# A change to a kernel

A Trainium2 kernel in raw Bass. Each change is traced through the code before it is run; then its result is given, and at the end why.

## The inputs

The reference program's inputs, by name, type and shape:

~~~text
dense_ctx: float32 [2048, 16]
ids: int32 [2048, 40]
tbl_0: float32 [1000, 32]
tbl_1: float32 [1250, 32]
tbl_2: float32 [1000, 32]
tbl_3: float32 [12500, 32]
tbl_4: float32 [1000, 32]
tbl_5: float32 [125000, 32]
tbl_6: float32 [12500, 32]
tbl_7: float32 [1000, 32]
tbl_8: float32 [1000, 32]
tbl_9: float32 [12500, 32]
tbl_10: float32 [12500, 32]
tbl_11: float32 [1000, 32]
tbl_12: float32 [125000, 32]
tbl_13: float32 [1000, 32]
tbl_14: float32 [125000, 32]
tbl_15: float32 [1250, 32]
tbl_16: float32 [125000, 32]
tbl_17: float32 [1250, 32]
tbl_18: float32 [1000, 32]
tbl_19: float32 [1250, 32]
tbl_20: float32 [1000, 32]
tbl_21: float32 [125000, 32]
tbl_22: float32 [125000, 32]
tbl_23: float32 [1000, 32]
tbl_24: float32 [12500, 32]
tbl_25: float32 [125000, 32]
tbl_26: float32 [1000, 32]
tbl_27: float32 [12500, 32]
tbl_28: float32 [1250, 32]
tbl_29: float32 [12500, 32]
tbl_30: float32 [1250, 32]
tbl_31: float32 [1000, 32]
tbl_32: float32 [1000, 32]
tbl_33: float32 [1000, 32]
tbl_34: float32 [1000, 32]
tbl_35: float32 [1250, 32]
tbl_36: float32 [1000, 32]
tbl_37: float32 [1250, 32]
tbl_38: float32 [1000, 32]
tbl_39: float32 [1250, 32]
W_top1: float32 [796, 512]
b_top1: float32 [512]
W_top2: float32 [512, 256]
b_top2: float32 [256]
W_top3: float32 [256, 1]
L0_rec_W: float32 [780, 32, 32]
~~~

## The kernel

This version passes the check below.

~~~python
from contextlib import ExitStack
import numpy as np
import concourse.bass as bass
from concourse import mybir
F32 = mybir.dt.float32
BF16 = mybir.dt.bfloat16
I32 = mybir.dt.int32
I16 = mybir.dt.int16
ACT = mybir.ActivationFunctionType
ALU = mybir.AluOpType
PART = 128
BATCH, FIELDS, EMB, DENSE = 2048, 40, 32, 16
HID1, HID2 = 512, 256
CHUNK = 512
CHUNKS = BATCH // CHUNK
Q = PART // EMB
GROUPS = FIELDS // Q
GATHERS = CHUNK // EMB
PAIRS = FIELDS * (FIELDS - 1) // 2
PER_KT = EMB // Q
DENSE_ROW = Q * (PER_KT - 1)
M1, M2 = HID1 // PART, HID2 // PART
def plan_quads():
    def inside(g, rs):
        others = [q for q in range(Q) if q not in rs]
        return [(r, (g, g, tuple(sorted(rs[at + 1:] + others)))) for at, r in enumerate(rs)]
    def packed(a, b, c, d):
        a, b, c, d = inside(a, [0, 1, 2]), inside(b, [3, 0, 1]), inside(c, [2, 3, 0]), inside(d, [1, 2, 3])
        return [dict(a + b[:1]), dict(b[1:] + c[:2]), dict(c[2:] + d)]
    quads = []
    for g in range(1, GROUPS):
        quads += [{r: (g, c, tuple(range(Q))) for r in range(Q)} for c in range(g)]
        if g == 1:
            a, b = inside(0, [0, 1, 2]), inside(1, [2, 3, 0])
            quads += [dict(a[:2] + b[:2]), dict(a[2:] + b[2:])]
        elif (g - 1) % Q == 0:
            quads += packed(*range(g - Q + 1, g + 1))
    return quads
QUAD = plan_quads()
QUADS = len(QUAD)
TOTAL = CHUNKS * QUADS
KT = -(-QUADS // PER_KT)
assert QUADS % PER_KT < PER_KT and sum(len(qs) for quad in QUAD for _, _, qs in quad.values()) == PAIRS
def groups_of(n):
    return {g for entry in QUAD[n].values() for g in entry[:2]}
def first_quad(g):
    return next(n for n in range(QUADS) if g in groups_of(n))
def last_quad(g):
    return [n for n in range(QUADS) if g in groups_of(n)][-1]
def halves_of(n):
    halves = []
    for half in range(2):
        there = [(r, QUAD[n][r][1]) for r in (2 * half, 2 * half + 1) if r in QUAD[n]]
        if len(there) == 2 and there[0][1] == there[1][1]:
            halves.append([(there[0][1], there[0][0], there[1][0])])
        else:
            halves.append([(c, r, r) for r, c in there])
    assert all(halves)
    return halves
ROW_SLOTS, ET_SLOTS, PROD_SLOTS = 6, 13, 3
PAIR_BANKS = 3
TRANSPOSE_AHEAD = 2
LOADS = [(0, 3), (3, 10), (10, 21), (21, 36), (36, QUADS)]
SPLITS = [(0, 0), (0, 1), (1, 0), (1, 1), (2, 0), (2, 1)]
ROUNDS = [(0, 0), (0, 1), (1, 0), (1, 1), (2, 0), (2, 1)]
LAYERS = [(KT, M1), (M1, M2), (M2, 1)]
MLP_OUTS = M1 + M2 + 1
MLP_STEPS = [(layer_, m_, k_) for layer_, (ins_, outs_) in enumerate(LAYERS)
             for m_ in range(outs_) for k_ in range(ins_)]
def mlp_out(layer, m):
    return sum(outs for _, outs in LAYERS[:layer]) + m
HOT_ROWS = 1000
HOT_FIELDS = [0, 2, 4, 7, 8, 11, 13, 18, 20, 23, 26, 31]
PERM = HOT_FIELDS + [f for f in range(FIELDS) if f not in HOT_FIELDS]
HOT_GROUPS = len(HOT_FIELDS) // Q
HOT_COUNT = (3, 3, 2, 2)
HOTS = [(t, g) for t in range(CHUNKS) for g in range(HOT_COUNT[t])]
GATHERED = [(t, g) for t in range(CHUNKS) for g in range(HOT_COUNT[t], GROUPS)]
UNITS, PARTS_OF = 8, 3
HOT_SLOTS = 4
def batches(steps):
    tiles = {}
    for step in steps:
        tiles.setdefault(step[1:4], []).append(step)
    cut = []
    for tile in tiles.values():
        starts = list(range(0, len(tile) - 1, 2))
        cut += [tile[a:b] for a, b in zip(starts, starts[1:] + [len(tile)])]
    return cut
def plan_sides():
    sides = {at: [] for at in range(0, TOTAL, 2)}
    for u in range(UNITS):
        if u >= HOT_SLOTS:
            sides[0].append(("hot", 2, u))
    for t in range(CHUNKS):
        mlp = [("mlp", t - 1) + step for step in MLP_STEPS] if t > 0 else []
        ahead = [[[("hot", h, u)] for u in range(UNITS)] for h, (t_, _) in enumerate(HOTS) if t_ == t + 1]
        first = LAYERS[0][0] * LAYERS[0][1]
        work = batches(mlp[:first]) + sum(ahead[:1], []) + batches(mlp[first:]) + sum(ahead[1:], [])
        costs = [sum(SIDE_COST[item[0]] for item in block) for block in work]
        a, b = (t * QUADS + n for n in SIDE_QUADS[t > 0])
        cycles = [at for at in sides if a <= at < b]
        done = 0
        for cycle, at in enumerate(cycles):
            share = sum(costs) * (cycle + 1) / len(cycles)
            while done < len(work) and sum(costs[:done]) + costs[done] / 2 <= share:
                if sides[at] and work[done][0][0] == "mlp":
                    break
                sides[at] += work[done]
                done += 1
        assert done == len(work)
    return sides
SIDE_COST = {"mlp": 0.9, "hot": 0.82}
SIDE_QUADS = [(8, QUADS - 1), (3, QUADS - 1)]
SIDES = plan_sides()
def use_of(item):
    return ("hot", item[1]) if item[0] == "hot" else ("mlp", item[1], mlp_out(item[2], item[3]))
USES = list(dict.fromkeys([("hot", 0), ("hot", 1)] + [use_of(item) for at in SIDES for item in SIDES[at]]))
USE_BEFORE = dict(zip(USES[1:], USES))
FIRST_UNIT = {item[1]: at for at, items in SIDES.items() for item in items if item[0] == "hot" and item[2] == 0}
SHORTENED_AT = {at - 4: h for h, at in FIRST_UNIT.items() if h > 2}
assert len(SHORTENED_AT) == len(HOTS) - 3 and min(SHORTENED_AT) >= 0
def wait(engine, semaphore, count):
    if count > 0:
        engine.wait_ge(semaphore, count)
def hots_until(t, g):
    return sum(h <= (t, g) for h in HOTS)
def gathered_until(t, g):
    return sum(h <= (t, g) for h in GATHERED)
def first_of_sum(kt, r):
    return next(n for n in range(kt * PER_KT, QUADS) if r in QUAD[n])
def last_of_sum(kt, r):
    return [n for n in range(kt * PER_KT, min((kt + 1) * PER_KT, QUADS)) if r in QUAD[n]][-1]
SIGNALS = [at for at in range(TOTAL)
           if at % 2 == 0 or at % QUADS % PER_KT == PER_KT - 1 or at % QUADS == QUADS - 1]
def summed_by(at):
    return next(k for k, signal in enumerate(SIGNALS) if signal >= at) + 1
def build(nc, ids, bases, table, hot_ids, hot_table, dense, wt, w1, b1, w2, b2, w3, out):
    ctx = ExitStack()
    with ctx:
        def sb(name, shape, dt=F32):
            return ctx.enter_context(nc.sbuf_tensor(name, shape, dt))
        def sem(name):
            return ctx.enter_context(nc.semaphore(name))
        weights = sb("weights", [PART, QUADS, PART])
        rows = sb("rows", [PART, ROW_SLOTS, CHUNK])
        eT = sb("eT", [PART, ET_SLOTS, CHUNK])
        prods = sb("prods", [PART, PROD_SLOTS, Q, CHUNK])
        zs = sb("zs", [PART, 2, KT, CHUNK])
        h1s = sb("h1s", [PART, M1, CHUNK])
        h2s = sb("h2s", [PART, M2, CHUNK])
        y_row = sb("y_row", [1, CHUNK])
        w1s = sb("w1s", [PART, KT, HID1])
        w2s = sb("w2s", [PART, M1, HID2])
        w3s = sb("w3s", [PART, M2])
        b1s = sb("b1s", [PART, M1])
        b2s = sb("b2s", [PART, M2])
        idx = sb("idx", [PART, GROUPS, CHUNKS, GATHERS], I32)
        base = sb("base", [PART, GROUPS], I32)
        dense_s = sb("dense_s", [DENSE, CHUNK])
        ids32 = sb("ids32", [PART, Q, CHUNK], I32)
        ids16 = sb("ids16", [PART, 2, Q, CHUNK], I16)
        code = sb("code", [PART, UNITS], I32)
        hot = sb("hot", [PART, HOT_SLOTS, Q, CHUNK], BF16)
        parts = sb("parts", [PART, HOT_GROUPS, PARTS_OF, Q * UNITS * EMB], BF16)
        select = sb("select", [PART, EMB + DENSE_ROW])
        place = sb("place", [DENSE, Q, EMB])
        tps = ctx.enter_context(nc.psum_tensor("tps", [PART, PAIR_BANKS, 2, CHUNK], F32))
        zps = ctx.enter_context(nc.psum_tensor("zps", [PART, CHUNK], F32))
        mlp_ps = ctx.enter_context(nc.psum_tensor("mlp_ps", [PART, CHUNK], F32))
        spare = zs[:, :, :, :].rearrange("p a k c -> p (a k c)")
        group_cols = Q * UNITS * EMB
        raw_parts = [spare[:, g * group_cols:(g + 1) * group_cols] for g in range(HOT_GROUPS)]
        spare_ids = spare[:, HOT_GROUPS * group_cols:HOT_GROUPS * group_cols + Q * CHUNK].bitcast(I32)
        wide_ids = [spare_ids if h == 1 else ids32[:, :, :].rearrange("p q c -> p (q c)") for h in range(len(HOTS))]
        between_banks = [mlp_ps[:, :]] * MLP_OUTS
        last_banks = [mlp_ps[:, :]] + [tps[:, at // 2, at % 2, :] for at in range(MLP_OUTS - 1)]
        ids_loaded = sem("ids_loaded")
        ids_based = sem("ids_based")
        rows_gathered = [sem(f"rows_gathered{s}") for s in range(ROW_SLOTS)]
        w_loaded = [sem(f"w_loaded{s}") for s in range(len(LOADS))]
        hot_ids_loaded = [sem(f"hot_ids_loaded{s}") for s in range(2)]
        hot_table_loaded = [sem(f"hot_table_loaded{g}") for g in range(HOT_GROUPS)]
        ids_short = sem("ids_short")
        rounded = sem("rounded")
        remainder = sem("remainder")
        hot_made = sem("hot_made")
        hot_used = sem("hot_used")
        hot_drained = sem("hot_drained")
        code_built = sem("code_built")
        consts_built = sem("consts_built")
        place_built = sem("place_built")
        mlp_loaded = sem("mlp_loaded")
        dense_loaded = sem("dense_loaded")
        transposed = sem("transposed")
        t_filled = sem("t_filled")
        multiplied = sem("multiplied")
        reduced = sem("reduced")
        z_drained = sem("z_drained")
        mlp_filled = sem("mlp_filled")
        mlp_drained = sem("mlp_drained")
        y_stored = sem("y_stored")
        gather_order = list(dict.fromkeys(g for _, g in GATHERED))
        def based_at(g):
            return gather_order.index(g) + 1
        def slot_free(engine, k):
            if k >= ET_SLOTS:
                t, g = divmod(k - ET_SLOTS, GROUPS)
                engine.wait_ge(multiplied, 2 * (t * QUADS + last_quad(g) + 1))
        def groups_there(engine, t, n):
            for g in sorted(groups_of(n)):
                if first_quad(g) == n and g < HOT_COUNT[t]:
                    engine.wait_ge(hot_drained, hots_until(t, g))
                elif first_quad(g) == n:
                    engine.wait_ge(transposed, gathered_until(t, g))
        block = ctx.enter_context(nc.Block())
        @block.sync
        def _(sp):
            def load_ids(h):
                t, g = HOTS[h]
                src = hot_ids[g, t].partition_broadcast(PART)
                sp.dma_start(wide_ids[h], src).then_inc(hot_ids_loaded[h % 2], 16)
            def load_dense(t):
                if t > 0:
                    sp.wait_ge(reduced, summed_by((t - 1) * QUADS + PER_KT * (KT - 1)))
                sp.dma_start(dense_s[:, :], dense[:, t * CHUNK:(t + 1) * CHUNK]).then_inc(dense_loaded, 16)
            def load_weights(a, b):
                for (from_, to), loaded in list(zip(LOADS, w_loaded))[a:b]:
                    sp.dma_start(weights[:, from_:to, :], wt[:, from_:to, :]).then_inc(loaded, 16)
            def load_table(g):
                sp.dma_start(raw_parts[g], hot_table[:, g]).then_inc(hot_table_loaded[g], 16)
            sp.dma_start(idx[:], ids).then_inc(ids_loaded, 16)
            sp.dma_start(base[:], bases).then_inc(ids_loaded, 16)
            load_table(0)
            load_ids(0)
            load_table(1)
            load_ids(1)
            load_weights(0, 1)
            load_table(2)
            load_weights(1, 2)
            for t in range(CHUNKS):
                for h in range(2, len(HOTS)):
                    if max(0, HOTS[h][0] - 1) == t:
                        if h == 2:
                            sp.wait_ge(hot_made, UNITS)
                        else:
                            sp.wait_ge(ids_short, h)
                        load_ids(h)
                    if h == 2 and t == 0:
                        load_weights(2, len(LOADS))
                load_dense(t)
        @block.gpsimd
        def _(pool):
            pool.iota(code[:, :], pattern=[[1, UNITS]], base=0, channel_multiplier=UNITS).then_inc(code_built, 1)
            pool.memset(place[:, :, :], 0.0).then_inc(place_built, 1)
            pool.wait_ge(place_built, 1)
            pool.affine_select(out=place[:, :, DENSE_ROW:], in_=place[:, :, DENSE_ROW:], compare_op=ALU.not_equal,
                               fill=1.0, base=0, pattern=[[-Q, Q], [-1, Q]],
                               channel_multiplier=1).then_inc(place_built, 1)
            for k, (t, g) in enumerate(GATHERED):
                wait(pool, ids_based, based_at(g))
                wait(pool, transposed, k - ROW_SLOTS + 1)
                for m in range(GATHERS):
                    pool.indirect_dma_start(
                        rows[:, k % ROW_SLOTS, m * EMB:(m + 1) * EMB], None, table,
                        bass.IndirectOffsetOnAxis(ap=idx[:, g, t, m:m + 1], axis=0),
                    ).then_inc(rows_gathered[k % ROW_SLOTS], 16)
        @block.scalar
        def _(act):
            def split_at(g, part):
                return SPLITS.index((g, part)) + 1
            def drain_z(t, kt):
                act.wait_ge(reduced, summed_by(t * QUADS + min((kt + 1) * PER_KT, QUADS) - 1))
                act.activation(zs[:, t % 2, kt, :], zps[:, :], ACT.Copy).then_inc(z_drained, 1)
            def drain_mlp(t, banks, layer, m):
                out_tile = mlp_out(layer, m)
                act.wait_ge(mlp_filled, t * MLP_OUTS + out_tile + 1)
                if layer < 2:
                    dst, bias = [(h1s, b1s), (h2s, b2s)][layer]
                    act.activation(dst[:, m, :], banks[out_tile], ACT.Relu,
                                   bias=bias[:, m:m + 1]).then_inc(mlp_drained, 1)
                else:
                    wait(act, y_stored, t * 16)
                    act.activation(y_row[:, :], banks[out_tile][0:1, :], ACT.Copy).then_inc(mlp_drained, 1)
                    act.wait_ge(mlp_drained, t * MLP_OUTS + MLP_OUTS)
                    act.dma_start(out[0:1, t * CHUNK:(t + 1) * CHUNK], y_row[:, :]).then_inc(y_stored, 16)
            def shorten(h):
                act.wait_ge(hot_ids_loaded[h % 2], 16 * (h // 2 + 1))
                wait(act, hot_made, (h - 1) * UNITS)
                act.activation(ids16[:, h % 2].rearrange("p q c -> p (q c)"), wide_ids[h],
                               ACT.Copy).then_inc(ids_short, 1)
            def round_part(g, part):
                if part == 0:
                    act.wait_ge(hot_table_loaded[g], 16)
                else:
                    act.wait_ge(remainder, split_at(g, part - 1))
                act.activation(parts[:, g, part, :], raw_parts[g], ACT.Copy).then_inc(rounded, 1)
            def drain_hot(h):
                t, g = HOTS[h]
                act.wait_ge(hot_used, (h + 1) * UNITS)
                slot_free(act, t * GROUPS + g)
                act.activation(eT[:, (t * GROUPS + g) % ET_SLOTS, :], mlp_ps[:, :], ACT.Copy).then_inc(hot_drained, 1)
            round_part(0, 0)
            round_part(0, 1)
            shorten(0)
            round_part(1, 0)
            shorten(1)
            round_part(1, 1)
            for dst, src in ((w1s, w1), (w2s, w2), (w3s, w3), (b1s, b1), (b2s, b2)):
                act.dma_start(dst[:], src).then_inc(mlp_loaded, 16)
            drain_hot(0)
            round_part(2, 0)
            shorten(2)
            drain_hot(1)
            round_part(2, 1)
            act.wait_ge(remainder, HOT_GROUPS * (PARTS_OF - 1))
            for at in range(0, TOTAL, 2):
                if at in SHORTENED_AT:
                    shorten(SHORTENED_AT[at])
                if at == QUADS // 2 * 2:
                    act.wait_ge(mlp_loaded, 16 * 5)
                for kind, *step in SIDES[at]:
                    if kind == "mlp":
                        t, layer, m, k = step
                        if k == LAYERS[layer][0] - 1:
                            drain_mlp(t, between_banks, layer, m)
                for summed in (at - 1, at):
                    if summed >= 0 and (summed % QUADS == QUADS - 1 or summed % QUADS % PER_KT == PER_KT - 1):
                        drain_z(summed // QUADS, summed % QUADS // PER_KT)
                for kind, *step in SIDES[at]:
                    if kind == "hot":
                        h, u = step
                        if u == UNITS - 1:
                            drain_hot(h)
            drain_z(CHUNKS - 1, KT - 1)
            for layer, (_, outs) in enumerate(LAYERS):
                for m in range(outs):
                    drain_mlp(CHUNKS - 1, last_banks, layer, m)
            act.wait_ge(y_stored, 16 * CHUNKS)
        @block.vector
        def _(dve):
            def rest(g, part):
                dve.wait_ge(rounded, ROUNDS.index((g, part)) + 1)
                if part == 1:
                    dve.wait_ge(remainder, SPLITS.index((g, 0)) + 1)
                dst = raw_parts[g] if part == 0 else parts[:, g, 2, :]
                dve.tensor_tensor(dst, raw_parts[g], parts[:, g, part, :], ALU.subtract).then_inc(remainder, 1)
            def make_unit(h, u):
                short = h > 0 or u >= 2
                if h == 0 and u == 0:
                    dve.wait_ge(hot_ids_loaded[0], 16)
                    dve.wait_ge(code_built, 1)
                elif u == (2 if h == 0 else 0):
                    dve.wait_ge(ids_short, h + 1)
                wait(dve, hot_used, h * UNITS + u - HOT_SLOTS + 1)
                dve.tensor_scalar(hot[:, (h * UNITS + u) % HOT_SLOTS], ids16[:, h % 2] if short else ids32[:, :, :],
                                  code[:, u:u + 1], None, ALU.is_equal).then_inc(hot_made, 1)
            def make_units_of(at):
                for kind, *step in SIDES[at]:
                    if kind == "hot":
                        make_unit(*step)
            def transpose(k):
                t, g = GATHERED[k]
                dve.wait_ge(rows_gathered[k % ROW_SLOTS], (k // ROW_SLOTS + 1) * (16 * GATHERS))
                slot_free(dve, t * GROUPS + g)
                dve.transpose(eT[:, (t * GROUPS + g) % ET_SLOTS, :], rows[:, k % ROW_SLOTS, :]).then_inc(transposed, 1)
            dve.wait_ge(ids_loaded, 32)
            for g in gather_order:
                group = idx[:, g].rearrange("p t m -> p (t m)")
                dve.tensor_tensor(group, group, base[:, g:g + 1].to_broadcast([PART, CHUNKS * GATHERS]),
                                  ALU.add).then_inc(ids_based, 1)
            dve.memset(select[:, :], 0.0).then_inc(consts_built, 1)
            dve.wait_ge(consts_built, 1)
            for q in range(Q):
                dve.memset(select[EMB * q:EMB * (q + 1), DENSE_ROW + q:DENSE_ROW + q + 1],
                           1.0).then_inc(consts_built, 1)
            rest(0, 0)
            for u in range(2):
                make_unit(0, u)
            rest(0, 1)
            for u in range(2, UNITS):
                make_unit(0, u)
                if u == 4:
                    rest(1, 0)
            rest(1, 1)
            for u in range(UNITS):
                make_unit(1, u)
            rest(2, 0)
            rest(2, 1)
            for u in range(HOT_SLOTS):
                make_unit(2, u)
            done = 0
            for at in range(TOTAL):
                t, n = divmod(at, QUADS)
                ahead = min(at + TRANSPOSE_AHEAD, TOTAL - 1)
                ahead = (ahead // QUADS, max(max(groups_of(n)) for n in range(ahead % QUADS + 1)))
                while done < len(GATHERED) and GATHERED[done] <= ahead:
                    transpose(done)
                    done += 1
                groups_there(dve, t, n)
                if at >= PROD_SLOTS:
                    dve.wait_ge(reduced, summed_by(at - PROD_SLOTS))
                dve.wait_ge(t_filled, at + 1)
                for half, banks in enumerate(halves_of(n)):
                    pair = (2 * at + half) % PAIR_BANKS
                    for c, r, to in banks:
                        last = dve.tensor_tensor(prods[:, at % PROD_SLOTS, r:to + 1, :],
                                                 tps[:, pair, r % 2:to % 2 + 1, :],
                                                 eT[:, (t * GROUPS + c) % ET_SLOTS, :].unsqueeze(1).to_broadcast(
                                                     [PART, to - r + 1, CHUNK]),
                                                 ALU.mult)
                    last.then_inc(multiplied, 1)
                if at == 0:
                    make_units_of(0)
                elif at % 2 == 1 and at + 1 < TOTAL:
                    make_units_of(at + 1)
        @block.tensor
        def _(pe):
            def transform(at):
                t, n = divmod(at, QUADS)
                if t == 0 and n in [a for a, _ in LOADS]:
                    pe.wait_ge(w_loaded[[a for a, _ in LOADS].index(n)], 16)
                groups_there(pe, t, n)
                wait(pe, multiplied, 2 * at - 1)
                for half in range(2):
                    for r in (2 * half, 2 * half + 1):
                        if r in QUAD[n]:
                            part = slice(EMB * r, EMB * (r + 1))
                            slot = (t * GROUPS + QUAD[n][r][0]) % ET_SLOTS
                            last = pe.matmul(tps[:, (2 * at + half) % PAIR_BANKS, r % 2, :], weights[part, n, :],
                                             eT[part, slot, :], start=True, stop=True)
                last.then_inc(t_filled, 1)
            def add_dense(t):
                pe.wait_ge(dense_loaded, 16 * (t + 1))
                if t == 0:
                    pe.wait_ge(place_built, 2)
                for r in range(Q):
                    pe.matmul(zps[EMB * r:EMB * (r + 1), :], place[:, r, :],
                              dense_s[:, :], start=True, stop=False)
            def reduce(at):
                t, n = divmod(at, QUADS)
                kt, slot = divmod(n, PER_KT)
                if slot == 0:
                    wait(pe, z_drained, t * KT + kt)
                    if kt == KT - 1:
                        add_dense(t)
                pe.wait_ge(multiplied, 2 * at + 2)
                for r in sorted(QUAD[n]):
                    off = DENSE_ROW - Q * slot
                    last = pe.matmul(zps[EMB * r:EMB * (r + 1), :], select[:, off:off + EMB],
                                     prods[:, at % PROD_SLOTS, r, :],
                                     start=kt < KT - 1 and n == first_of_sum(kt, r), stop=n == last_of_sum(kt, r))
                if at in SIGNALS:
                    last.then_inc(reduced, 1)
            def bank_free(use):
                kind, *before = USE_BEFORE[use]
                if kind == "hot":
                    pe.wait_ge(hot_drained, before[0] + 1)
                else:
                    pe.wait_ge(mlp_drained, before[0] * MLP_OUTS + before[1] + 1)
            def look_up(h, u):
                t, g = HOTS[h]
                at = h * UNITS + u
                if u == 0 and h > 0:
                    bank_free(("hot", h))
                pe.wait_ge(hot_made, at + 1)
                for part in range(PARTS_OF):
                    if t == 0 and u == 0:
                        if part < 2:
                            pe.wait_ge(rounded, ROUNDS.index((g, part)) + 1)
                        else:
                            pe.wait_ge(remainder, SPLITS.index((g, 1)) + 1)
                    for q in range(Q):
                        col = (q * UNITS + u) * EMB
                        last = pe.matmul(mlp_ps[EMB * q:EMB * (q + 1), :], parts[:, g, part, col:col + EMB],
                                         hot[:, at % HOT_SLOTS, q, :], start=u == 0 and part == 0,
                                         stop=u == UNITS - 1 and part == PARTS_OF - 1)
                last.then_inc(hot_used, 1)
            def mlp(t, banks, layer, m, k):
                out_tile = mlp_out(layer, m)
                if k == 0 and banks is between_banks:
                    bank_free(("mlp", t, out_tile))
                if m == 0 and layer > 0:
                    pe.wait_ge(mlp_drained, t * MLP_OUTS + mlp_out(layer - 1, k) + 1)
                if layer == 0 and m == 0:
                    pe.wait_ge(z_drained, t * KT + k + 1)
                w = [w1s, w2s][layer][:, k, m * PART:(m + 1) * PART] if layer < 2 else w3s[:, k:k + 1]
                x = [zs[:, t % 2, k, :], h1s[:, k % M1, :], h2s[:, k % M2, :]][layer]
                dst = banks[out_tile] if layer < 2 else banks[out_tile][0:1, :]
                end = k == LAYERS[layer][0] - 1
                last = pe.matmul(dst, w, x, start=k == 0, stop=end)
                if end:
                    last.then_inc(mlp_filled, 1)
            for h in range(2):
                for u in range(UNITS):
                    look_up(h, u)
            pe.wait_ge(consts_built, 1 + Q)
            for at in range(0, TOTAL, 2):
                transform(at)
                if at == 0:
                    for u in range(HOT_SLOTS):
                        look_up(2, u)
                steps = [item for item in SIDES[at] if item[0] == "mlp"]
                if at == QUADS // 2 * 2:
                    pe.wait_ge(mlp_loaded, 16 * 5)
                for _, t, layer, m, k in steps:
                    mlp(t, between_banks, layer, m, k)
                if not steps and at > 0:
                    reduce(at - 1)
                transform(at + 1)
                if steps:
                    reduce(at - 1)
                reduce(at)
                for kind, *step in SIDES[at]:
                    if kind == "hot":
                        look_up(*step)
            reduce(TOTAL - 1)
            wait(pe, mlp_drained, (CHUNKS - 1) * MLP_OUTS)
            for layer, (ins, outs) in enumerate(LAYERS):
                for k in range(ins):
                    for m in range(outs):
                        mlp(CHUNKS - 1, last_banks, layer, m, k)
def kernel(**inputs):
    import concourse.bacc as bacc
    from concourse.bass_utils import run_bass_kernel_spmd
    x = {name: np.asarray(a) for name, a in inputs.items()}
    ids = x["ids"][:, PERM].reshape(CHUNKS, GATHERS, EMB, GROUPS, Q).transpose(4, 2, 3, 0, 1)
    ids = ids.reshape(PART, GROUPS, CHUNKS, GATHERS)
    tables = [x[f"tbl_{f}"] for f in range(FIELDS)]
    first = np.cumsum([0] + [len(a) for a in tables[:-1]], dtype=np.int32)
    bases = np.repeat(first[PERM].reshape(GROUPS, Q).T, EMB, axis=0)
    hot_ids = x["ids"][:, HOT_FIELDS].reshape(CHUNKS, CHUNK, HOT_GROUPS, Q).transpose(2, 0, 3, 1)
    hot_table = np.zeros((HOT_GROUPS, Q, PART * UNITS, EMB), tables[0].dtype)
    for at, f in enumerate(HOT_FIELDS):
        hot_table[at // Q, at % Q, :HOT_ROWS] = tables[f]
    hot_table = hot_table.reshape(HOT_GROUPS, Q, PART, UNITS * EMB).transpose(2, 0, 1, 3)
    number = {}
    for a in range(FIELDS):
        for b in range(a + 1, FIELDS):
            number[a, b] = len(number)
    w = x["L0_rec_W"]
    wt = np.zeros((Q, EMB, QUADS, Q, EMB), w.dtype)
    w1 = np.zeros((KT, PART, HID1), x["W_top1"].dtype)
    for n in range(QUADS):
        for r, (g, c, qs) in QUAD[n].items():
            for q in qs:
                a, b = PERM[c * Q + q], PERM[g * Q + r]
                k = number[min(a, b), max(a, b)]
                wt[r, :, n, q, :] = w[k].T if a < b else w[k]
                w1[n // PER_KT, EMB * r + Q * (n % PER_KT) + q] = x["W_top1"][k]
    for d in range(DENSE):
        w1[KT - 1, EMB * (d // Q) + DENSE_ROW + d % Q] = x["W_top1"][PAIRS + d]
    arrays = {
        "ids": ids,
        "bases": bases,
        "table": np.concatenate(tables),
        "hot_ids": hot_ids.reshape(HOT_GROUPS, CHUNKS, Q * CHUNK),
        "hot_table": hot_table.reshape(PART, HOT_GROUPS, Q * UNITS * EMB),
        "dense": x["dense_ctx"].T,
        "wt": wt.reshape(PART, QUADS, PART),
        "w1": w1.transpose(1, 0, 2),
        "b1": x["b_top1"].reshape(M1, PART).T,
        "w2": x["W_top2"].reshape(M1, PART, HID2).transpose(1, 0, 2),
        "b2": x["b_top2"].reshape(M2, PART).T,
        "w3": x["W_top3"].reshape(M2, PART).T,
    }
    arrays = {f"in_{name}": np.ascontiguousarray(a) for name, a in arrays.items()}
    nc = bacc.Bacc("TRN2", target_bir_lowering=False, num_devices=1)
    aps = {name: nc.dram_tensor(name, a.shape, mybir.dt.from_np(a.dtype), kind="ExternalInput").ap()
           for name, a in arrays.items()}
    out = nc.dram_tensor("out_y", (BATCH, 1), F32, kind="ExternalOutput").ap()
    build(nc, aps["in_ids"], aps["in_bases"], aps["in_table"], aps["in_hot_ids"],
          aps["in_hot_table"], aps["in_dense"], aps["in_wt"],
          aps["in_w1"], aps["in_b1"], aps["in_w2"], aps["in_b2"], aps["in_w3"], out.rearrange("b o -> o b"))
    r = run_bass_kernel_spmd(nc, [arrays], core_ids=[0])
    return r.results[0]["out_y"]
~~~

## The check

Each version is built for the chip and then run in the instruction-level simulator with its race detector on. The run must end, and the outputs must be finite and agree with the reference within bounds. A version can fail by a data race, a semaphore race, a deadlock, NaN or inf, wrong values, a read of memory that it has not written, or a refusal by the build. The simulator fills memory that was never written with NaN and refuses most reads of bytes that still belong to an earlier tile. The race detector takes semaphore waits and drains, with what follows from them, as order. Queue order serves between TensorE's matmuls and transposes, except in the row-tile case below; on another engine it does not order a compute instruction's write after an earlier compute instruction's read, whatever the distance. It also counts as data races, when nothing orders them, two engines on one PSUM bank and 32-partition quadrant, reads included; two matmuls from different row tiles of one tiling mode into one bank and quadrant; and two Pool instructions in which different Q7 cores both read or both write the same 16 partitions, the cores being counted from each operand's start partition. A wait on an engine's compute instruction covers its earlier compute instructions. Most reads of SBUF or PSUM bytes last written under another tensor's name are refused, padding included.

## Change 1, to the kernel above

~~~diff
--- before.py
+++ after.py
@@ -61,6 +61,7 @@
 PAIR_BANKS = 3
 TRANSPOSE_AHEAD = 2
 LOADS = [(0, 3), (3, 10), (10, 21), (21, 36), (36, QUADS)]
+HOT_BY_ACT = 1
 SPLITS = [(0, 0), (0, 1), (1, 0), (1, 1), (2, 0), (2, 1)]
 ROUNDS = [(0, 0), (0, 1), (1, 0), (1, 1), (2, 0), (2, 1)]
 LAYERS = [(KT, M1), (M1, M2), (M2, 1)]
@@ -125,6 +126,9 @@
         engine.wait_ge(semaphore, count)
 def hots_until(t, g):
     return sum(h <= (t, g) for h in HOTS)
+def made_until(h, u, by_act):
+    return sum((HOTS[h_][0] == HOT_BY_ACT) == by_act for h_ in range(len(HOTS)) for u_ in range(UNITS)
+               if (h_, u_) <= (h, u))
 def gathered_until(t, g):
     return sum(h <= (t, g) for h in GATHERED)
 def first_of_sum(kt, r):
@@ -161,6 +165,8 @@
         ids32 = sb("ids32", [PART, Q, CHUNK], I32)
         ids16 = sb("ids16", [PART, 2, Q, CHUNK], I16)
         code = sb("code", [PART, UNITS], I32)
+        minus_code = sb("minus_code", [PART, UNITS])
+        ones = sb("ones", [PART, 1])
         hot = sb("hot", [PART, HOT_SLOTS, Q, CHUNK], BF16)
         parts = sb("parts", [PART, HOT_GROUPS, PARTS_OF, Q * UNITS * EMB], BF16)
         select = sb("select", [PART, EMB + DENSE_ROW])
@@ -184,7 +190,9 @@
         ids_short = sem("ids_short")
         rounded = sem("rounded")
         remainder = sem("remainder")
-        hot_made = sem("hot_made")
+        hot_made_dve = sem("hot_made_dve")
+        hot_made_act = sem("hot_made_act")
+        codes_turned = sem("codes_turned")
         hot_used = sem("hot_used")
         hot_drained = sem("hot_drained")
         code_built = sem("code_built")
@@ -242,7 +250,7 @@
                 for h in range(2, len(HOTS)):
                     if max(0, HOTS[h][0] - 1) == t:
                         if h == 2:
-                            sp.wait_ge(hot_made, UNITS)
+                            sp.wait_ge(hot_made_dve, UNITS)
                         else:
                             sp.wait_ge(ids_short, h)
                         load_ids(h)
@@ -286,7 +294,8 @@
                     act.dma_start(out[0:1, t * CHUNK:(t + 1) * CHUNK], y_row[:, :]).then_inc(y_stored, 16)
             def shorten(h):
                 act.wait_ge(hot_ids_loaded[h % 2], 16 * (h // 2 + 1))
-                wait(act, hot_made, (h - 1) * UNITS)
+                if h >= 2 and HOTS[h - 2][0] != HOT_BY_ACT:
+                    act.wait_ge(hot_made_dve, made_until(h - 2, UNITS - 1, False))
                 act.activation(ids16[:, h % 2].rearrange("p q c -> p (q c)"), wide_ids[h],
                                ACT.Copy).then_inc(ids_short, 1)
             def round_part(g, part):
@@ -295,6 +304,14 @@
                 else:
                     act.wait_ge(remainder, split_at(g, part - 1))
                 act.activation(parts[:, g, part, :], raw_parts[g], ACT.Copy).then_inc(rounded, 1)
+            def make_unit(h, u):
+                if u == 0:
+                    act.wait_ge(ids_short, h + 1)
+                act.wait_ge(hot_used, h * UNITS + u - HOT_SLOTS + 1)
+                columns = hot[:, (h * UNITS + u) % HOT_SLOTS].rearrange("p q c -> p (q c)")
+                act.activation(columns, ids16[:, h % 2].rearrange("p q c -> p (q c)"), ACT.Abs,
+                               bias=minus_code[:, u:u + 1])
+                act.activation(columns, columns, ACT.Relu, scale=-1.0, bias=ones[:, 0:1]).then_inc(hot_made_act, 1)
             def drain_hot(h):
                 t, g = HOTS[h]
                 act.wait_ge(hot_used, (h + 1) * UNITS)
@@ -313,6 +330,10 @@
             shorten(2)
             drain_hot(1)
             round_part(2, 1)
+            act.wait_ge(code_built, 1)
+            act.activation(minus_code[:, :], code[:, :], ACT.Copy, scale=-1.0).then_inc(codes_turned, 1)
+            act.wait_ge(codes_turned, 1)
+            act.wait_ge(consts_built, 2 + Q)
             act.wait_ge(remainder, HOT_GROUPS * (PARTS_OF - 1))
             for at in range(0, TOTAL, 2):
                 if at in SHORTENED_AT:
@@ -332,6 +353,9 @@
                         h, u = step
                         if u == UNITS - 1:
                             drain_hot(h)
+                for kind, *step in SIDES.get(at + 2, []):
+                    if kind == "hot" and HOTS[step[0]][0] == HOT_BY_ACT:
+                        make_unit(*step)
             drain_z(CHUNKS - 1, KT - 1)
             for layer, (_, outs) in enumerate(LAYERS):
                 for m in range(outs):
@@ -354,10 +378,10 @@
                     dve.wait_ge(ids_short, h + 1)
                 wait(dve, hot_used, h * UNITS + u - HOT_SLOTS + 1)
                 dve.tensor_scalar(hot[:, (h * UNITS + u) % HOT_SLOTS], ids16[:, h % 2] if short else ids32[:, :, :],
-                                  code[:, u:u + 1], None, ALU.is_equal).then_inc(hot_made, 1)
+                                  code[:, u:u + 1], None, ALU.is_equal).then_inc(hot_made_dve, 1)
             def make_units_of(at):
                 for kind, *step in SIDES[at]:
-                    if kind == "hot":
+                    if kind == "hot" and HOTS[step[0]][0] != HOT_BY_ACT:
                         make_unit(*step)
             def transpose(k):
                 t, g = GATHERED[k]
@@ -374,6 +398,7 @@
             for q in range(Q):
                 dve.memset(select[EMB * q:EMB * (q + 1), DENSE_ROW + q:DENSE_ROW + q + 1],
                            1.0).then_inc(consts_built, 1)
+            dve.memset(ones[:, :], 1.0).then_inc(consts_built, 1)
             rest(0, 0)
             for u in range(2):
                 make_unit(0, u)
@@ -463,7 +488,10 @@
                 at = h * UNITS + u
                 if u == 0 and h > 0:
                     bank_free(("hot", h))
-                pe.wait_ge(hot_made, at + 1)
+                if t == HOT_BY_ACT:
+                    pe.wait_ge(hot_made_act, made_until(h, u, True))
+                else:
+                    pe.wait_ge(hot_made_dve, made_until(h, u, False))
                 for part in range(PARTS_OF):
                     if t == 0 and u == 0:
                         if part < 2:
~~~

### Trace

1. The diff, hunk by hunk.
 - `HOT_BY_ACT = 1`: lookups of chunk t=1 (h=3,4,5) change maker.
 - `made_until(h, u, by_act)`: counts units per maker.
 - New SBUF tensors `minus_code` [128,8] F32 and `ones` [128,1] F32.
 - `hot_made` splits into `hot_made_dve` and `hot_made_act`; `codes_turned` is new.
 - SP: the wait before `load_ids(2)` moves to `hot_made_dve`.
 - `shorten`: its wait becomes conditional on who reads `ids16` for h-2.
 - ACT `make_unit`: Abs into a `hot` slot, then Relu over the same slot.
 - ACT prologue: builds `minus_code`, waits `consts_built` at 2+Q.
 - ACT loop: makes the units of cycle at+2.
 - DVE: `make_units_of` skips t=1; `ones` memset increments `consts_built`.
 - PE `look_up`: the wait is chosen by t.

2. Sizes: GROUPS is 10, and the quads are 45 plus 2, 3 and 3, so QUADS=53 and TOTAL=212. HOTS has 10 entries: h=0..2 for t=0, 3..5 for t=1, 6 and 7 for t=2, 8 and 9 for t=3. SBUF growth is 36 bytes per partition before padding, which needs no sum.

3. Where do the t=1 units fall? For t=0, `SIDE_QUADS` gives even `at` from 8 to 50, 22 cycles for 24 units. Unit i goes to the first cycle with (cycle+1)·24/22 ≥ i+0.5. Unit 0 (h=3,u=0) is at 8, unit 7 at 20, unit 8 (h=4) at 22, unit 16 (h=5) at 38, unit 23 at 50. ACT makes them one cycle earlier, at 6 through 48. Every at+2 reached is an even key, or missing only past the end, which `.get(at + 2, [])` covers.

4. Counts. PE at h=3,u=0 waits `hot_made_act` ≥ 1, and at h=5,u=7 waits 24; ACT increments 24 times. For DVE, h=2,u=7 is 24, h=6,u=0 is 25, h=9,u=7 is 56; DVE makes 16+8+16+16=56. The counts agree, and each semaphore has one incrementing engine.

5. Can ACT block the loop by making units early? At at=6, unit (3,0) waits `hot_used` ≥ 3·8+0-4+1=21. Units (2,0..3) are looked up after `transform(0)`, and (2,4..7) are in `SIDES[0]`, so 24 arrives from cycle 0. In the middle, at at=20, unit (4,0) waits 29, which is unit (3,4), looked up several cycles before. At at=48, unit (5,7) waits 44, unit (5,3), also earlier. The unit four back always lies at or before the cycle ACT has reached, and the z drains of that cycle are issued before `make_unit`. No wait cycle forms. DVE unit (6,0) waits 45, from h=5 lookups that need only ACT makes from at ≤ 48; it closes too.

6. `shorten` without a wait when h-2 belongs to ACT: does h=5 overwrite `ids16` slot 1 while Abs of h=3 still reads it? Queue order does not order that write after the read. `shorten(5)` runs at at=34. `drain_hot(3)` at at=20 has done `act.wait_ge(hot_used, 32)`; PE reached that only after `hot_made_act` ≥ 8, whose last Relu covers the earlier Abs instructions. The chain of waits orders it. `shorten(6)` comes at or after 52, when `drain_hot(4)` has run, and `shorten(7)` comes after `drain_hot(5)` at 50. For h=4, the wait is `made_until(2,7,False)`=24; for h=8 it is `made_until(6,7,False)`=32. All closed. The loads into `ids32` still wait `ids_short` ≥ h.

7. Constants. `minus_code` reads `code` after `code_built` ≥ 1, and `act.wait_ge(codes_turned, 1)` stands before its first use as bias. `ones` is the sixth `consts_built` increment, and ACT waits 2+4=6. PE still waits 5, which the preceding DVE memsets supply in queue order. Every byte is written under its own name before its first read.

8. Arithmetic and operands. Abs gives |id − code| with code=8p+u, integers below 1024. Bf16 rounding keeps 0 as 0 and 1 as 1, and never brings a larger value below 1. Relu(1 − x) is then 1 on a match and 0 otherwise. ScalarE reads and writes SBUF, and the biases are [128,1] F32 columns. The Trainium skill lists abs and relu as filler in every table set. The intended values are right.

9. The slot itself. Who last touched `hot` slot (3·8+0)%4=0 before Abs writes it? DVE wrote unit (2,4) and PE read it through lookup 20; `hot_used` ≥ 21 orders both. DVE's later writes to ACT's slots likewise wait `hot_used`, from (6,0) onward. Reuse between units closes.

10. Inside one unit: what orders the two ACT instructions? `act.activation(columns, ids16..., ACT.Abs, bias=...)` carries no `.then_inc`, and the next line is `act.activation(columns, columns, ACT.Relu, ...)`, with no wait and no drain between. The second reads all 2048 columns that the first writes, and writes the same bytes again. The queue is FIFO, so the issue order is fixed; is that enough? The Trainium skill's VectorE page states that consecutive instructions without a semaphore can read stale data, and its stale-operand measurement includes a ScalarE accumulator output used as the next operation's scale. It gives no completion order for a full ScalarE tile. The check counts waits and drains as order and grants queue order only between TensorE instructions. The wait on `hot_used` stands before Abs and says nothing about its completion. The increment on `hot_made_act` comes after Relu, so it orders PE but not the pair.

11. Could another wait separate them? They are adjacent in the same function, and each `make_unit` call emits exactly this pair. The read-after-write and write-after-write on `columns` remain unordered in all 24 units, first at (3,0) in iteration at=6. By contrast, `minus_code` was given its own semaphore and wait on the same engine.

12. Weighing: counts, progress, initialisation and arithmetic close. The one open place is the in-place Relu over Abs's output, present on every schedule and reached early in chunk 0. Stale values could follow from it, but the unordered access itself is met first. The forecast is a data race on `hot`. What remains for a pass is the possibility that an adjacent read after a write on ScalarE is taken as ordered.

Verdict before the run: it fails with a data race (chance of passing: 8 in 100).

### Result

The version failed with a data race.

~~~text
RaceCondition: Single-core race (core 0)
READ(hot) without proper synchronization with prior op WRITE(hot) which is Activation instruction #20, but this READ is only synchronized with Activation instructions through #19.
Prior Instruction I-1631 : ACT Activation wait:S[hot_used]>=21 out=[dt.bfloat16@hot_set:[[8192, 128], [1, 2048]]] in=[dt.int16@ids16_set+2048:[[4096, 128], [1, 2048]], dt.float32@minus_code_set:[[8, 128], [1, 1]], 1, 0] func=ActivationFunctionType.Abs 
Current Instruction I-1632 : ACT Activation out=[dt.bfloat16@hot_set:[[8192, 128], [1, 2048]]] in=[dt.bfloat16@hot_set:[[8192, 128], [1, 2048]], dt.float32@ones_set:[[1, 128], [1, 1]], -1, 0] func=ActivationFunctionType.Relu  update:S[hot_made_act]++1
~~~

## Trying a fix

Step 10 found this fault. READ(hot) is Relu I-1632; WRITE(hot) is Abs I-1631, Activation #20, with order only through #19. Abs needs its own increment and Relu a wait on it; `hot_made_act` must remain after Relu, since it releases PE.

~~~diff
--- before.py
+++ after.py
@@ -194,4 +194,5 @@
         hot_made_act = sem("hot_made_act")
         codes_turned = sem("codes_turned")
+        distances_made = sem("distances_made")
         hot_used = sem("hot_used")
         hot_drained = sem("hot_drained")
@@ -311,5 +312,6 @@
                 columns = hot[:, (h * UNITS + u) % HOT_SLOTS].rearrange("p q c -> p (q c)")
                 act.activation(columns, ids16[:, h % 2].rearrange("p q c -> p (q c)"), ACT.Abs,
-                               bias=minus_code[:, u:u + 1])
+                               bias=minus_code[:, u:u + 1]).then_inc(distances_made, 1)
+                act.wait_ge(distances_made, made_until(h, u, True))
                 act.activation(columns, columns, ACT.Relu, scale=-1.0, bias=ones[:, 0:1]).then_inc(hot_made_act, 1)
             def drain_hot(h):
~~~

Each Abs adds one to `distances_made`, and `made_until(h, u, True)` runs from 1 at (3,0) to 24 at (5,7), so every Relu waits for exactly its own Abs. The wait depends only on an instruction already issued, so it adds no deadlock, and no SBUF is added. Slot reuse, `ids16` reuse and the biases are ordered by existing waits. The remaining risk is a fault after unit (3,0) that the first race hid, or a value difference in ScalarE's bf16 path. Chance of passing: 91 in 100.

The patched version passed the check.

The run confirms that the increment on Abs and the wait before Relu close the race and that no second fault was hidden; the patched version was not run on a chip. The patch cures the fault and keeps the whole change. It gives up only the overlap of each Relu with its own Abs. The one `make_unit` on ACT issues every such pair, so the printed code shows no other place to mend.

## Why change 1 failed

The deciding rule is the check's: waits and drains count as order, and queue order serves only between TensorE instructions. Before the change one DVE `tensor_scalar` with `ALU.is_equal` made each unit, so no intermediate value passed through `hot`.

Chip harm is unclear. The Trainium skill's ScalarE page says that back-to-back ACTIVATEs overlap by about 93 ns. None of the runs shown here was made on a chip.

The trace in hindsight. The forecast was right, by the right cause. Step 10 decided it, and step 11 rightly placed the first case at unit (3,0). One side sentence of step 6 is too broad: only the `ids32` loads for h ≥ 3 wait `ids_short` ≥ h, while `load_ids(2)` waits `hot_made_dve` ≥ 8, the wait that step 1 noted; the forecast does not rest on it.

Recounted: 53 quads, 24 ACT units, 56 DVE units, and waits of 21, 29, 44 and 45 all hold. For `shorten`, 24 for h=4 and 32 for h=8 also hold.

The patched version keeps the conditional `shorten` wait, the early making of units and the `ones` and `minus_code` setup, so its pass bears out under the check what steps 4 to 9 concluded about them.

To carry over. When one instruction on an engine other than TensorE is split into two that pass a tile between them, check that a wait or a drain orders the second after the first; a wait on the first, or on a later compute instruction of the same engine that precedes the second, serves. Here the in-place Relu had only queue order after Abs.
